# A change to a kernel

A Trainium2 kernel in raw Bass. Each change is traced through the code before it is run; then its result is given, and at the end why.

## The kernel

This version passes the check below. Parts that the changes do not touch are left out, as marked.

~~~python
from contextlib import ExitStack
import concourse.bass as bass
from concourse import mybir
ALU = mybir.AluOpType
ACT = mybir.ActivationFunctionType
AX = mybir.AxisListType
F32 = mybir.dt.float32
BF16 = mybir.dt.bfloat16
F16 = mybir.dt.float16
class Steps:
    def __init__(self, engine, semaphore):
        self.engine, self.semaphore, self.base, self.count = engine, semaphore, 0, 0
    def mark(self, instruction):
        instruction.then_inc(self.semaphore, 1)
        self.count += 1
        return self.count
    def wait(self, mark):
        self.engine.wait_ge(self.semaphore, self.base + mark)
def metaformer_block(nc, x, Wq, Wk, Wv, Wp, bp, lif_w, Wg, W1, b1, W2, b2, out):
    T, B, N, C = x.shape
    TB = T * B
    E, _, HID = W1.shape
# ... lines 23 to 38 stand in the diff
            return ctx.enter_context(nc.sbuf_tensor(name, shape, dt))
# ... lines 40 to 92 stand in the diff
        ffn_in = sem("ffn_in")
        consts = sem("consts")
        dve = sem("dve_step")
        actst = sem("act_step")
        pools = sem("pool_step")
        lw_exp = sem("lw_exp")
        sg_ready = sem("sg_ready")
        w_turned = sem("w_turned")
        w_ready = sem("w_ready")
        wp_split = sem("wp_split")
        var_ready = sem("var_ready")
        std_ready = sem("std_ready")
# ... lines 105 to 126 stand in the diff
        logits_done = sem("logits_done")
        gate_in = sem("gate_in")
        gate_exp = sem("gate_exp")
        score_ready = sem("score_ready")
        up_done = sem("up_done")
        gelu_done = sem("gelu_done")
        down_done = sem("down_done")
        y_added = sem("y_added")
# ... lines 135 to 141 stand in the diff
                sp.dma_start(X[:, R * g:R * g + R, :], x_v[:, R * g:R * g + R, :]).then_inc(x_in[g], 16)
            sp.dma_start(W1_s[:], W1.rearrange("e c h -> c e h")).then_inc(ffn_in, 16)
            sp.dma_start(W2_s[:], W2.rearrange("e (b h) c -> h e b c", h=128)).then_inc(ffn_in, 16)
            sp.dma_start(b1r[:], b1.rearrange("e (b h) -> (e b) h", h=128)).then_inc(ffn_in, 16)
            sp.dma_start(b2b[:], b2.rearrange("e c -> (e c)").partition_broadcast(128)
                         .rearrange("p (e c) -> p e c", c=C)).then_inc(ffn_in, 16)
            for g in range(G):
                sp.wait_ge(x_in[g], 16)
                sp.sem_inc(x_ready, 1)
            for g in range(G):
                sp.wait_ge(out_ready, g + 1)
                sp.dma_start(out_v[:, R * g:R * g + R, :], X[:, R * g:R * g + R, :]).then_inc(stored, 16)
            sp.wait_ge(stored, 16 * G)
        @block.gpsimd
# ... lines 156 to 171 stand in the diff
            m = steps.mark(m1)
            steps.wait(m)
            pool.affine_select(out=mask[:], in_=mask[:], compare_op=ALU.is_ge, fill=0.0, base=D - 1,
# ... lines 175 to 194 stand in the diff
                for i, w in enumerate((Wq, Wk, Wv, Wp)):
                    act.dma_start(wrow[:, i, :], w).then_inc(w_in, 16)
                act.dma_start(lw[:], lif_w.partition_broadcast(128)).then_inc(w_in, 16)
                act.dma_start(bp_c[:], bp.rearrange("(c a) -> c a", a=1)).then_inc(w_in, 16)
                act.dma_start(Wg_s[:], Wg).then_inc(w_in, 16)
            act.wait_ge(w_in, 16 * 7)
            nc.scalar.activation(sg[:], lw[:], ACT.Exp, scale=-1.0).then_inc(lw_exp, 1)
# ... lines 202 to 266 stand in the diff
            for g in range(G):
                for c0, c1 in CUTS:
                    for e in range(E):
                        for hb in range(HB):
# ... lines 271 to 277 stand in the diff
        @block.vector
        def _(v):
            steps = Steps(v, dve)
            do = steps.mark
            do(v.memset(lneps1[:], LN1_EPS))
            do(v.memset(lneps2[:], LN2_EPS))
            def chain(ins):
                steps.wait(do(ins))
            v.wait_ge(lw_exp, 1)
            chain(v.tensor_scalar(osg[:], sg[:], 1.0, None, ALU.add))
            chain(v.reciprocal(sg[:], osg[:]))
# ... lines 289 to 388 stand in the diff
            ex = gt[:, 1]
            chain(v.tensor_reduce(g1[:, 1, :], ex, AX.X, ALU.add))
            def first_largest(src, m, hit):
                chain(v.tensor_reduce(m, src, AX.X, ALU.max))
                chain(v.tensor_tensor(gt[:, 2], src, bc(m), ALU.is_equal))
                chain(v.tensor_tensor(gt[:, 2], gt[:, 2], rk, ALU.mult))
                chain(v.tensor_reduce(g1[:, 5, :], gt[:, 2], AX.X, ALU.max))
                chain(v.tensor_tensor(hit, gt[:, 2], bc(g1[:, 5, :]), ALU.is_equal))
            first_largest(ex, g1[:, 2, :], gt[:, 3])
            chain(v.scalar_tensor_tensor(gt[:, 4], gt[:, 3], -2.0, ex, ALU.mult, ALU.add))
            first_largest(gt[:, 4], g1[:, 3, :], gt[:, 5])
            chain(v.tensor_tensor(g1[:, 2, :], g1[:, 2, :], g1[:, 3, :], ALU.add))
            chain(v.scalar_tensor_tensor(g1[:, 2, :], g1[:, 1, :], GATE_EPS, g1[:, 2, :], ALU.mult, ALU.add))
            chain(v.reciprocal(g1[:, 4, :], g1[:, 2, :]))
            chain(v.tensor_tensor(gt[:, 3], gt[:, 3], gt[:, 5], ALU.add))
            chain(v.tensor_tensor(gt[:, 4], gt[:, 3], ex, ALU.mult))
            chain(v.tensor_tensor(score[:], gt[:, 4], bc(g1[:, 4, :]), ALU.mult))
            v.wait_ge(ffn_in, 16 * 4)
            v.wait_ge(w_turned, 2)
            v.tensor_copy(b1c[:], PS[:, 1, 0:E * HB]).then_inc(score_ready, 1)
            v.wait_ge(xn_ready, 2 * G)
            k = 0
            for g in range(G):
# ... lines 412 to 425 stand in the diff
                        steps.wait(m)
                        v.sem_inc(y_added, 1)
                        k += 1
                v.sem_inc(out_ready, 1)
        @block.tensor
        def _(pe):
            pe.wait_ge(consts, NCONST)
            pe.wait_ge(w_in, 16 * 7)
            for i in range(4):
# ... lines 435 to 557 stand in the diff
                                      start=(hb == 0), stop=(hb == HB - 1))
                m.then_inc(down_done, 1)
            pe.wait_ge(score_ready, 1)
            items = [(g, c0, c1, e) for g in range(G) for c0, c1 in CUTS for e in range(E)]
            for k, it in enumerate(items):
                up(k, *it)
                if k:
                    down(k - 1, *items[k - 1])
            down(len(items) - 1, *items[-1])
_INS = ["x", "L0_conv_Wq", "L0_conv_Wk", "L0_conv_Wv", "L0_conv_Wp", "L0_conv_bp", "lif_w", "L0_ffn_Wg",
        "L0_ffn_W1", "L0_ffn_b1", "L0_ffn_W2", "L0_ffn_b2"]
def kernel(**inputs):
    import numpy as np
    import concourse.bacc as bacc
    from concourse import mybir as mb
    from concourse.bass_utils import run_bass_kernel_spmd
    lifs = [np.reshape(inputs[f"L0_conv_{n}"], (1,)) for n in ("wq", "wk", "wv", "wa", "wp")]
    inputs = {**inputs, "lif_w": np.concatenate(lifs)}
    nc = bacc.Bacc("TRN2", target_bir_lowering=False, num_devices=1)
    arrays, args = {}, []
    for name in _INS:
        a = np.ascontiguousarray(inputs[name])
        arrays[f"in_{name}"] = a
        args.append(nc.dram_tensor(f"in_{name}", a.shape, mb.dt.from_np(a.dtype), kind="ExternalInput").ap())
    out = nc.dram_tensor("out", inputs["x"].shape, mb.dt.float32, kind="ExternalOutput").ap()
# ... lines 583 to 585 left out
~~~

## The check

Each version is built for the chip and then run in the instruction-level simulator with its race detector on. The run must end, and the outputs must be finite and agree with the reference within bounds. A version can fail by a data race, a semaphore race, a deadlock, NaN or inf, wrong values, a read of memory that it has not written, or a refusal by the build. The simulator fills memory that was never written with NaN and refuses most reads of bytes that still belong to an earlier tile. The race detector takes semaphore waits and drains, with what follows from them, as order. Queue order serves between TensorE's matmuls and transposes, except in the row-tile case below; on another engine it does not order a compute instruction's write after an earlier compute instruction's read, whatever the distance. It also counts as data races, when nothing orders them, two engines on one PSUM bank and 32-partition quadrant, reads included; two matmuls from different row tiles of one tiling mode into one bank and quadrant; and two Pool instructions in which different Q7 cores both read or both write the same 16 partitions, the cores being counted from each operand's start partition. A wait on an engine's compute instruction covers its earlier compute instructions. Most reads of SBUF or PSUM bytes last written under another tensor's name are refused, padding included.

## Change 1, to the kernel above

~~~diff
--- before.py
+++ after.py
@@ -23,16 +23,54 @@
     HB = HID // 128
     HEADS = 8
     D = C // HEADS
-    R = 7
-    G = N // R
     NPAD = 64
     PAIRS = TB // 2
     LN1_EPS, LN2_EPS, GATE_EPS = 1e-6, 1e-5, 1e-6
-    assert C == 128 and TB == 128 and HID % 128 == 0 and N % R == 0 and N <= NPAD
+    TOK = TB * N
+    TILES = TOK // 128
+    R = 7
+    G = TILES // R
+    SB = 8
+    BLOCKS = TB // SB
+    BC = SB * N
+    LAG = 7
+    SLOTS = BLOCKS + LAG
+    assert C == 128 and TB == 128 and HID % 128 == 0 and TOK % (128 * R) == 0 and N <= NPAD and BC <= 512
     W = R * 128
-    CUTS = [(0, 512), (512, W)]
-    x_v = x.rearrange("t b n c -> (t b) n c")
-    out_v = out.rearrange("t b n c -> (t b) n c")
+    CUTS = [(0, 4), (4, R)]
+    BT = BLOCKS // T
+    x_v = x.rearrange("t b n c -> (t b n) c").rearrange("(k p) c -> p k c", p=128)
+    out_v = out.rearrange("t b n c -> (t b n) c").rearrange("(k p) c -> p k c", p=128)
+    def norm1_block(g):
+        return W * g // BC
+    def norm2_block(g):
+        return (W * (g + 1) - 1) // BC
+    norm1_slot = {g: norm1_block(g) - 3 for g in range(G)}
+    norm2_slot = {g: norm2_block(g) + LAG + 1 for g in range(G)}
+    END = max(norm2_slot.values()) + 2
+    def ring_items(slot):
+        got = []
+        for g in range(G):
+            if (norm1_slot[g] + 1 if norm1_slot[g] > -1 else -1) == slot:
+                got += [("turn", 0, g, c) for c in range(2)]
+        if slot + 1 < BLOCKS:
+            got += [("qkv", w, slot + 1, 0) for w in range(3)]
+        if 0 <= slot + 1 - LAG < BLOCKS:
+            got.append(("qkv", 3, slot + 1 - LAG, 0))
+        for g in range(G):
+            if norm2_slot[g] + 1 == slot:
+                got += [("turn", 1, g, c) for c in range(2)]
+        return got
+    def norms(slot):
+        return ([(0, g) for g in range(G) if max(norm1_slot[g], -1) == slot]
+                + [(1, g) for g in range(G) if norm2_slot[g] == slot])
+    norm_order = [x for s in range(-1, END) for x in norms(s)]
+    norm_rank = {x: i for i, x in enumerate(norm_order)}
+    item_rank, ring = {}, {}
+    for s in range(-1, END):
+        ring[s] = ring_items(s)
+        for it in ring[s]:
+            item_rank[it] = len(item_rank)
     ctx = ExitStack()
     with ctx:
         def sb(name, shape, dt=F32):
@@ -40,53 +78,54 @@
         def sem(name):
             return ctx.enter_context(nc.semaphore(name))
         PS = ctx.enter_context(nc.psum_tensor("PS", [128, 8, 512], F32))
-        def banks(b, n, cols):
-            return PS[:, b:b + n, :].rearrange("p b c -> p (b c)")[:, 0:cols]
-        X = sb("X", [128, N, C])
+        RING, KVT_BANK, KV_BANK, Y_BANK, PERM_BANK = 0, 2, 3, 5, 7
+        X = sb("X", [128, TILES, C])
         XD = sb("XD", [128, R, C])
         XN = sb("XN", [128, R, C])
-        xT = sb("xT", [128, N, TB])
-        spikes = sb("spikes", [128, 3, TB, NPAD], BF16)
-        H = [sb(f"H{i}", [128, 3, W]) for i in range(2)]
-        V = sb("V", [128, 3 * R, B])
-        KT = [sb(f"KT{i}", [128, 4, 128], BF16) for i in range(2)]
-        VT = [sb(f"VT{i}", [128, 4, 128], BF16) for i in range(2)]
+        xT = sb("xT", [128, TOK])
+        spikes = [sb(f"spikes{i}", [128, 3, SB, NPAD], BF16) for i in range(2)]
+        H = [sb(f"H{i}", [128, SB, 4, N]) for i in range(3)]
+        U = sb("U", [128, 4, N])
+        VV = sb("VV", [128, 4, N])
+        OM = sb("OM", [128, 4, N])
+        KVT = [sb(f"KVT{i}", [128, 2, 4, 128], BF16) for i in range(2)]
         KV = [sb(f"KV{i}", [128, 4, 2, 128], BF16) for i in range(2)]
         Y = sb("Y", [128, C, PAIRS], F16)
-        ysp = [sb(f"ysp{i}", [128, W], BF16) for i in range(2)]
-        osp = [sb(f"osp{i}", [128, W], BF16) for i in range(2)]
+        HY = sb("HY", [128, N, B])
+        VY = sb("VY", [128, N, B])
+        ysp = [sb(f"ysp{i}", [128, B, N], BF16) for i in range(2)]
+        osp = sb("osp", [128, TOK], BF16)
         shift = sb("shift", [128, 2, 304], F16)
         mask = sb("mask", [128, HEADS, D])
         identf = sb("identf", [128, 128])
         identb = sb("identb", [128, 128], BF16)
-        ones = H[1][:, 0, 0:608].rearrange("p (a b) -> p a b", a=2)
-        wrow = H[1][:, 1, 0:512].rearrange("p (a b) -> p a b", a=4)
+        ones = HY[:].rearrange("p n b -> p (n b)")[:, 0:608].rearrange("p (a b) -> p a b", a=2)
+        wrow = HY[:].rearrange("p n b -> p (n b)")[:, 608:1120].rearrange("p (a b) -> p a b", a=4)
         wT = sb("wT", [128, 4, C])
         wpT = sb("wpT", [128, 3, C], BF16)
-        wres = sb("wres", [128, 2, C])
+        wres = VY[:].rearrange("p n b -> p (n b)")[:, 0:2 * C].rearrange("p (a b) -> p a b", a=2)
         bp_c = sb("bp_c", [128, 1])
         bsg = sb("bsg", [128, 1])
         lw = sb("lw", [128, 5])
         sg = sb("sg", [128, 5])
         osg = sb("osg", [128, 5])
-        stats = sb("stats", [128, N, 6])
-        ln = sb("ln", [128, 6, N])
-        mean, rstd = ln[:, 0, :], ln[:, 5, :]
+        stats = sb("stats", [128, TILES, 6])
+        ln = sb("ln", [128, 2, 6, TILES])
         Wg_s = sb("Wg_s", [128, E])
         W1_s = sb("W1_s", [128, E, HID])
         W2_s = sb("W2_s", [128, E, HB, C])
         b1r = sb("b1r", [E * HB, 128])
         b1c = sb("b1c", [128, E * HB])
         b2b = sb("b2b", [128, E, C])
-        g1 = sb("g1", [128, 6, N])
+        g1 = sb("g1", [128, 6, TILES])
         rank = sb("rank", [128, E])
-        score = sb("score", [128, N, E])
+        score = sb("score", [128, TILES, E])
         lneps1 = sb("lneps1", [128, 1])
         lneps2 = sb("lneps2", [128, 1])
-        free = spikes[:].rearrange("p w t n -> p (w t n)").bitcast(F32)
+        free = Y[:].rearrange("p c n -> p (c n)").bitcast(F32)
         hid = [free[:, i * HB * 512:(i + 1) * HB * 512].rearrange("p (b c) -> p b c", b=HB) for i in range(2)]
-        gt = free[:, 4096:4096 + 6 * N * E].rearrange("p (k n e) -> p k n e", k=6, e=E)
-        XD2 = free[:, 8192:9216].rearrange("p (k a c) -> p k a c", k=2, c=C)
+        gt = osp[:].bitcast(F32)[:, 0:6 * TILES * E].rearrange("p (k n e) -> p k n e", k=6, e=E)
+        XD2 = H[0][:].rearrange("p s w n -> p (s w n)")[:, 0:1024].rearrange("p (k a c) -> p k a c", k=2, c=C)
         x_in = [sem(f"x_in{g}") for g in range(G)]
         x_ready = sem("x_ready")
         w_in = sem("w_in")
@@ -105,22 +144,19 @@
         rstd_ready = sem("rstd_ready")
         xn_ready = sem("xn_ready")
         xt_turned = sem("xt_turned")
-        xt_copied = sem("xt_copied")
-        qkv_done = sem("qkv_done")
-        qkv_copied = sem("qkv_copied")
-        h_used = sem("h_used")
+        ring_done = sem("ring_done")
+        ring_copied = sem("ring_copied")
+        block_done = sem("block_done")
         kvt_turned = sem("kvt_turned")
-        kt_copied = sem("kt_copied")
-        vt_copied = sem("vt_copied")
+        kvt_copied = sem("kvt_copied")
         kv_done = sem("kv_done")
         kv_masked = sem("kv_masked")
         y_done = sem("y_done")
         y_copied = sem("y_copied")
         perm_done = sem("perm_done")
         perm_copied = sem("perm_copied")
+        hy_used = sem("hy_used")
         ysp_ready = sem("ysp_ready")
-        wp_done = sem("wp_done")
-        wp_copied = sem("wp_copied")
         osp_ready = sem("osp_ready")
         osp_turned = sem("osp_turned")
         res_added = sem("res_added")
@@ -135,7 +171,7 @@
         out_ready = sem("out_ready")
         stored = sem("stored")
         block = ctx.enter_context(nc.Block())
-        NW_DMAS = 10
+        PERM = [(n, min(n + 14, N)) for n in range(0, N, 14)]
         @block.sync
         def _(sp):
             for g in range(G):
@@ -156,16 +192,22 @@
         def _(pool):
             steps = Steps(pool, pools)
             steps.mark(pool.memset(ones, 1.0))
-            steps.mark(pool.memset(spikes[:, :, :, N:NPAD], 0.0))
+            steps.mark(pool.memset(spikes[0][:, :, :, N:NPAD], 0.0))
+            steps.mark(pool.memset(spikes[1][:, :, :, N:NPAD], 0.0))
             pool.memset(Y[:], 0.0).then_inc(consts, 1)
-            steps.wait(2)
+            steps.wait(3)
             one = ones[:, 0, 0:128]
             pool.affine_select(out=identf[:], in_=one, compare_op=ALU.is_equal, fill=0.0, base=0,
                                pattern=[[-1, 128]], channel_multiplier=1).then_inc(consts, 1)
             pool.affine_select(out=identb[:], in_=one, compare_op=ALU.is_equal, fill=0.0, base=0,
                                pattern=[[-1, 128]], channel_multiplier=1).then_inc(consts, 1)
             pool.affine_select(out=shift[:], in_=ones, compare_op=ALU.is_equal, fill=0.0, base=127,
-                               pattern=[[-64, 2], [-1, 304]], channel_multiplier=1).then_inc(consts, 1)
+                               pattern=[[-64, 2], [-1, 304]], channel_multiplier=1).then_inc(pools, 1)
+            steps.count += 1
+            steps.wait(steps.count)
+            pool.memset(shift[64:128, 0, :], 0.0).then_inc(consts, 1)
+            pool.memset(shift[0:64, 1, :], 0.0).then_inc(consts, 1)
+            pool.wait_ge(consts, 5)
             m1 = pool.affine_select(out=mask[:], in_=ones[:, 0, 0:128].rearrange("p (h d) -> p h d", d=D),
                                     compare_op=ALU.is_ge, fill=0.0, base=0,
                                     pattern=[[-D, HEADS], [0, D]], channel_multiplier=1)
@@ -175,20 +217,18 @@
                                pattern=[[D, HEADS], [0, D]], channel_multiplier=-1).then_inc(consts, 1)
             pool.iota(rank[:], pattern=[[-1, E]], base=E, channel_multiplier=0,
                       allow_small_or_imprecise_dtypes=True).then_inc(consts, 1)
-            for phase in range(2):
-                pool.wait_ge(rstd_ready, phase + 1)
-                for g in range(G):
-                    rows = X[:, R * g:R * g + R, :]
-                    bc = lambda c: c[:, R * g:R * g + R].unsqueeze(2).to_broadcast([128, R, C])
-                    k = phase * G + g
-                    if k:
-                        pool.wait_ge(xn_ready, k)
-                    m = steps.mark(pool.tensor_tensor(XD[:], rows, bc(mean), ALU.subtract))
-                    steps.wait(m)
-                    if k:
-                        pool.wait_ge(xt_turned, k)
-                    pool.tensor_tensor(XN[:], XD[:], bc(rstd), ALU.mult).then_inc(xn_ready, 1)
-        NCONST = 6
+            for k, (phase, g) in enumerate(norm_order):
+                rows = X[:, R * g:R * g + R, :]
+                bc = lambda row: ln[:, phase, row, R * g:R * g + R].unsqueeze(2).to_broadcast([128, R, C])
+                pool.wait_ge(rstd_ready, k + 1)
+                if k:
+                    pool.wait_ge(xn_ready, k)
+                m = steps.mark(pool.tensor_tensor(XD[:], rows, bc(0), ALU.subtract))
+                steps.wait(m)
+                if k:
+                    pool.wait_ge(xt_turned, k)
+                pool.tensor_tensor(XN[:], XD[:], bc(5), ALU.mult).then_inc(xn_ready, 1)
+        NCONST = 7
         @block.scalar
         def _(act):
             with nc.allow_non_contiguous_dma(reason="a column of biases"):
@@ -202,65 +242,69 @@
             act.wait_ge(w_turned, 1)
             nc.scalar.activation(wT[:].rearrange("p a c -> p (a c)"), PS[:, 0, :], ACT.Copy).then_inc(w_ready, 1)
             act.wait_ge(sg_ready, 1)
-            def spread(phase, eps):
-                act.wait_ge(var_ready, phase + 1)
-                nc.scalar.activation(ln[:, 4, :], ln[:, 3, :], ACT.Sqrt, bias=eps, scale=1.0 / C).then_inc(std_ready, 1)
-            def copy_turned(g, k):
-                act.wait_ge(xt_turned, k + 1)
-                nc.scalar.activation(xT[:, R * g:R * g + R, :].rearrange("p n t -> p (n t)"),
-                                     banks(6, 2, W), ACT.Copy).then_inc(xt_copied, 1)
-            spread(0, lneps1[:])
-            copy_turned(0, 0)
-            for g in range(G):
-                if g + 1 < G:
-                    copy_turned(g + 1, g + 1)
-                if g >= 2:
-                    act.wait_ge(h_used, g - 1)
-                for w in range(3):
-                    act.wait_ge(qkv_done, 3 * g + w + 1)
-                    nc.scalar.activation(H[g % 2][:, w, :], banks(2 * w, 2, W), ACT.Copy,
-                                         scale=sg[:, w:w + 1]).then_inc(qkv_copied, 1)
-            NI = PAIRS // 4
-            def y_copy(i):
-                act.wait_ge(y_done, i + 1)
-                for par in range(2):
-                    rows = slice(64 * par, 64 * par + N)
-                    src = PS[rows, 4:6, :].rearrange("p b (i h c) -> p (b i) h c", i=2, h=2)[:, :, par, :]
-                    nc.scalar.activation(Y[rows, :, 4 * i:4 * i + 4].rearrange("p c i -> p i c"), src,
-                                         ACT.Copy).then_inc(y_copied, 1)
-            for i in range(NI):
-                act.wait_ge(kvt_turned, 2 * i + 2)
+            def spread(phase, g):
+                act.wait_ge(var_ready, norm_rank[phase, g] + 1)
+                cols = slice(R * g, R * g + R)
+                nc.scalar.activation(ln[:, phase, 4, cols], ln[:, phase, 3, cols], ACT.Sqrt,
+                                     bias=(lneps1, lneps2)[phase][:], scale=1.0 / C).then_inc(std_ready, 1)
+            def copy_item(item):
+                kind, w, b, c = item
+                n = item_rank[item]
+                act.wait_ge(ring_done, n + 1)
+                bank = PS[:, RING + n % 2, :]
+                if kind == "turn":
+                    k0, k1 = (R * b + x for x in CUTS[c])
+                    nc.scalar.activation(xT[:, 128 * k0:128 * k1], bank[:, 0:128 * (k1 - k0)],
+                                         ACT.Copy).then_inc(ring_copied, 1)
+                    return
+                slot = b + (LAG if w == 3 else 0)
+                if slot >= 3:
+                    act.wait_ge(block_done, slot - 2)
+                dst = H[slot % 3][:, :, w, :]
+                src = bank[:, 0:BC].rearrange("p (s n) -> p s n", n=N)
+                if w == 3:
+                    nc.scalar.activation(dst, src, ACT.Identity, scale=sg[:, 4:5],
+                                         bias=bsg[:, 0:1]).then_inc(ring_copied, 1)
+                else:
+                    nc.scalar.activation(dst, src, ACT.Copy, scale=sg[:, w:w + 1]).then_inc(ring_copied, 1)
+            def copy_kvt(i):
+                act.wait_ge(kvt_turned, i + 1)
                 if i >= 2:
                     act.wait_ge(kv_done, i - 1)
-                nc.scalar.activation(VT[i % 2][:].rearrange("p a c -> p (a c)"), PS[:, 1, :],
-                                     ACT.Copy).then_inc(vt_copied, 1)
-                if i:
-                    y_copy(i - 1)
-            y_copy(NI - 1)
-            def copy_perm(g):
-                act.wait_ge(perm_done, g + 1)
-                if g >= 2:
-                    act.wait_ge(ysp_ready, g - 1)
-                for par in range(2):
-                    dst = H[g % 2][:, 0, :].rearrange("p (r a) -> p r a", a=2)[:, :, par]
-                    nc.scalar.activation(dst, PS[:, par, 0:W // 2], ACT.Copy,
-                                         scale=sg[:, 3:4]).then_inc(perm_copied, 1)
-            def copy_wp(g):
-                act.wait_ge(wp_done, g + 1)
-                if g >= 2:
-                    act.wait_ge(osp_ready, g - 1)
-                nc.scalar.activation(H[g % 2][:, 1, :], banks(2, 2, W), ACT.Identity, scale=sg[:, 4:5],
-                                     bias=bsg[:, 0:1]).then_inc(wp_copied, 1)
-            act.wait_ge(h_used, G)
-            for g in range(G + 1):
-                if g < G:
-                    copy_perm(g)
-                if g:
-                    copy_wp(g - 1)
-            spread(1, lneps2[:])
-            act.wait_ge(qkv_done, 3 * G)
-            for g in range(G):
-                copy_turned(g, G + g)
+                nc.scalar.activation(KVT[i % 2][:].rearrange("p w a c -> p (w a c)"), PS[:, KVT_BANK, :].bitcast(BF16),
+                                     ACT.Copy).then_inc(kvt_copied, 1)
+            def copy_y(i):
+                for half in range(2):
+                    act.wait_ge(y_done, 2 * i + half + 1)
+                    for par in range(2):
+                        rows = slice(64 * par, 64 * par + N)
+                        src = PS[rows, Y_BANK + half, :].rearrange("p (i h c) -> p i h c", i=2, h=2)[:, :, par, :]
+                        p0 = 4 * i + 2 * half
+                        nc.scalar.activation(Y[rows, :, p0:p0 + 2].rearrange("p c i -> p i c"), src,
+                                             ACT.Copy, scale=D ** -0.5).then_inc(y_copied, 1)
+            def copy_perm(t):
+                if t:
+                    act.wait_ge(hy_used, t)
+                for c, (n0, n1) in enumerate(PERM):
+                    act.wait_ge(perm_done, len(PERM) * t + c + 1)
+                    k = n1 - n0
+                    src = PS[:, PERM_BANK, 0:k * B].rearrange("p (n h j) -> p n h j", n=k, h=2)
+                    dst = HY[:, n0:n1, :].rearrange("p n (j h) -> p n h j", h=2)
+                    nc.scalar.activation(dst, src, ACT.Copy, scale=sg[:, 3:4]).then_inc(perm_copied, 1)
+            for slot in range(-1, END):
+                if slot < 0:
+                    for x_ in norms(slot):
+                        spread(*x_)
+                for it in ring[slot]:
+                    copy_item(it)
+                if 1 <= slot <= BLOCKS:
+                    copy_kvt(slot - 1)
+                    copy_y(slot - 1)
+                    if slot % BT == 0:
+                        copy_perm(slot // BT - 1)
+                if slot >= 0:
+                    for x_ in norms(slot):
+                        spread(*x_)
             act.wait_ge(gate_in, 1)
             nc.scalar.activation(gt[:, 1], gt[:, 0], ACT.Exp).then_inc(gate_exp, 1)
             k = 0
@@ -271,7 +315,8 @@
                             act.wait_ge(up_done, k + 1)
                             if k >= 2 * HB:
                                 act.wait_ge(down_done, k // HB - 1)
-                            nc.scalar.activation(hid[(k // HB) % 2][:, hb, 0:c1 - c0], PS[:, hb, 0:c1 - c0],
+                            cols = slice(0, 128 * (c1 - c0))
+                            nc.scalar.activation(hid[(k // HB) % 2][:, hb, cols], PS[:, hb, cols],
                                                  ACT.Gelu, bias=b1c[:, e * HB + hb:e * HB + hb + 1]
                                                  ).then_inc(gelu_done, 1)
                             k += 1
@@ -289,100 +334,115 @@
             chain(v.tensor_scalar(osg[:], sg[:], -1.0, 1.0, ALU.mult, ALU.add))
             v.wait_ge(w_in, 16 * 7)
             v.tensor_tensor(bsg[:], bp_c[:], sg[:, 4:5], ALU.mult).then_inc(sg_ready, 1)
-            def ln_math(phase):
-                s = stats[:].rearrange("p n s -> p s n")
-                a = do(v.tensor_tensor(ln[:, 1, :], s[:, 1, :], s[:, 4, :], ALU.subtract))
-                b = do(v.tensor_tensor(ln[:, 0, :], s[:, 1, :], s[:, 4, :], ALU.add))
-                c = do(v.tensor_tensor(ln[:, 2, :], s[:, 2, :], s[:, 5, :], ALU.add))
-                steps.wait(a)
-                d = do(v.tensor_tensor(ln[:, 1, :], ln[:, 1, :], ln[:, 1, :], ALU.mult))
-                steps.wait(d)
-                v.scalar_tensor_tensor(ln[:, 3, :], ln[:, 1, :], C / 4.0, ln[:, 2, :], ALU.mult,
+            def norm_stats(phase, g):
+                for k in range(R * g, R * g + R):
+                    last = do(v.bn_stats(stats[:, k, :], X[:, k, :]))
+                steps.wait(last)
+                s = stats[:, R * g:R * g + R, :].rearrange("p n s -> p s n")
+                l = ln[:, phase, :, R * g:R * g + R]
+                a = do(v.tensor_tensor(l[:, 1, :], s[:, 1, :], s[:, 4, :], ALU.subtract))
+                b = do(v.tensor_tensor(l[:, 0, :], s[:, 1, :], s[:, 4, :], ALU.add))
+                c = do(v.tensor_tensor(l[:, 2, :], s[:, 2, :], s[:, 5, :], ALU.add))
+                steps.wait(c)
+                d = do(v.tensor_tensor(l[:, 1, :], l[:, 1, :], l[:, 1, :], ALU.mult))
+                chain(v.tensor_scalar(l[:, 0, :], l[:, 0, :], 0.5, None, ALU.mult))
+                v.scalar_tensor_tensor(l[:, 3, :], l[:, 1, :], C / 4.0, l[:, 2, :], ALU.mult,
                                        ALU.add).then_inc(var_ready, 1)
-                steps.wait(b)
-                chain(v.tensor_scalar(ln[:, 0, :], ln[:, 0, :], 0.5, None, ALU.mult))
-                v.wait_ge(std_ready, phase + 1)
-                v.reciprocal(ln[:, 5, :], ln[:, 4, :]).then_inc(rstd_ready, 1)
-            for g in range(G):
-                v.wait_ge(x_ready, g + 1)
-                for r in range(R):
-                    last = do(v.bn_stats(stats[:, R * g + r, :], X[:, R * g + r, :]))
-            steps.wait(last)
-            ln_math(0)
+            def norm_spread(phase, g):
+                l = ln[:, phase, :, R * g:R * g + R]
+                v.wait_ge(std_ready, norm_rank[phase, g] + 1)
+                v.reciprocal(l[:, 5, :], l[:, 4, :]).then_inc(rstd_ready, 1)
+            def add_residual(g):
+                v.wait_ge(osp_turned, g + 1)
+                rows = X[:, R * g:R * g + R, :].rearrange("p n c -> p (n c)")
+                v.wait_ge(xn_ready, norm_rank[0, g] + 1)
+                v.tensor_tensor(rows, PS[:, PERM_BANK, :].bitcast(BF16)[:, 0:W], rows,
+                                ALU.add).then_inc(res_added, 1)
+                v.wait_ge(res_added, g + 1)
             v.wait_ge(w_ready, 1)
             WpT = wT[:, 3, :]
             chain(v.tensor_copy(wpT[:, 0, :], WpT))
             chain(v.tensor_tensor(wres[:, 0, :], WpT, wpT[:, 0, :], ALU.subtract))
             chain(v.tensor_copy(wpT[:, 1, :], wres[:, 0, :]))
             chain(v.tensor_tensor(wres[:, 1, :], wres[:, 0, :], wpT[:, 1, :], ALU.subtract))
-            v.tensor_copy(wpT[:, 2, :], wres[:, 1, :]).then_inc(wp_split, 1)
-            def lif(h, rows, parts, out_ap, in_ap, done):
-                hv = h.rearrange("p (r t b) -> p r t b", t=T, b=B)
-                vv = V[:, 0:rows, :]
-                left = None
-                for t in range(T):
-                    if t:
-                        steps.wait(left)
-                        for n, (r0, r1, w) in enumerate(parts):
-                            last = do(v.scalar_tensor_tensor(hv[:, r0:r1, t, :], vv[:, r0:r1, :], osg[:, w:w + 1],
-                                                             hv[:, r0:r1, t, :], ALU.mult, ALU.add))
-                        steps.wait(last)
-                    if t < T - 1:
-                        left = do(v.scalar_tensor_tensor(vv, hv[:, :, t, :], 1.0, hv[:, :, t, :], ALU.is_lt,
-                                                         ALU.mult))
-                return v.tensor_scalar(out_ap, in_ap, 1.0, None, ALU.is_ge).then_inc(done, 1)
-            v.wait_ge(consts, NCONST)
-            for g in range(G):
-                v.wait_ge(qkv_copied, 3 * g + 3)
-                lif(H[g % 2][:].rearrange("p w c -> p (w c)"), 3 * R, [(w * R, w * R + R, w) for w in range(3)],
-                    spikes[:, :, :, R * g:R * g + R].rearrange("p w t n -> p w n t"),
-                    H[g % 2][:].rearrange("p w (n t) -> p w n t", t=TB), h_used)
-            NI = PAIRS // 4
+            m = do(v.tensor_copy(wpT[:, 2, :], wres[:, 1, :]))
+            steps.wait(m)
+            do(v.memset(OM[:], 1.0))
+            do(v.memset(U[:], 0.0))
+            steps.wait(steps.count)
+            for w, col in enumerate((0, 1, 2, 4)):
+                do(v.tensor_scalar(OM[:, w, :], OM[:, w, :], osg[:, col:col + 1], None, ALU.mult))
+            v.memset(VY[:], 0.0).then_inc(wp_split, 1)
+            steps.wait(steps.count)
             def mask_kv(i):
                 v.wait_ge(kv_done, i + 1)
                 if i >= 2:
-                    v.wait_ge(y_done, i - 1)
-                src = PS[:, 2:4, :].rearrange("p h (i c) -> p h i c", i=4)
+                    v.wait_ge(y_done, 2 * i - 2)
+                src = PS[:, KV_BANK:KV_BANK + 2, :].rearrange("p h (i c) -> p h i c", i=4)
                 dst = KV[i % 2][:].rearrange("p i h c -> p h i c")
                 mb = mask[:].rearrange("p h d -> p (h d)").unsqueeze(1).to_broadcast([128, 8, 128])
                 mb = mb.rearrange("p (h i) c -> p h i c", h=2)
                 v.tensor_tensor(dst, src, mb, ALU.mult).then_inc(kv_masked, 1)
-            for i in range(NI):
-                v.wait_ge(kvt_turned, 2 * i + 1)
-                if i >= 2:
-                    v.wait_ge(kv_done, i - 1)
-                v.tensor_copy(KT[i % 2][:].rearrange("p a c -> p (a c)"), PS[:, 0, :]).then_inc(kt_copied, 1)
-                if i:
-                    mask_kv(i - 1)
-            mask_kv(NI - 1)
-            for g in range(G + 2):
-                if g < G:
-                    v.wait_ge(perm_copied, 2 * g + 2)
-                    if g >= 2:
-                        v.wait_ge(wp_done, g - 1)
-                    lif(H[g % 2][:, 0, :], R, [(0, R, 3)], ysp[g % 2][:], H[g % 2][:, 0, :], ysp_ready)
-                if 1 <= g <= G:
-                    v.wait_ge(wp_copied, g)
-                    if g >= 3:
-                        v.wait_ge(osp_turned, g - 2)
-                    lif(H[(g - 1) % 2][:, 1, :], R, [(0, R, 4)], osp[(g - 1) % 2][:], H[(g - 1) % 2][:, 1, :],
-                        osp_ready)
-                if g >= 2:
-                    k = g - 2
-                    v.wait_ge(osp_turned, k + 1)
-                    rows = X[:, R * k:R * k + R, :].rearrange("p n c -> p (n c)")
-                    m = v.tensor_tensor(rows, PS[:, 4, :].bitcast(BF16)[:, 0:W], rows, ALU.add)
-                    m.then_inc(res_added, 1)
-                    v.wait_ge(res_added, k + 1)
-                    for r in range(R):
-                        last = do(v.bn_stats(stats[:, R * k + r, :], X[:, R * k + r, :]))
-            steps.wait(last)
-            v.wait_ge(xn_ready, G)
-            ln_math(1)
-            bc = lambda a: a.unsqueeze(2).to_broadcast([128, N, E])
+            def y_lif(t):
+                v.wait_ge(perm_copied, len(PERM) * (t + 1))
+                if t >= 2:
+                    v.wait_ge(ring_done, item_rank["qkv", 3, BT * (t - 1) - 1, 0] + 1)
+                flat = lambda a: a[:].rearrange("p n b -> p (n b)")
+                chain(v.scalar_tensor_tensor(flat(HY), flat(VY), osg[:, 3:4], flat(HY), ALU.mult, ALU.add))
+                v.tensor_scalar(ysp[t % 2][:].rearrange("p b n -> p n b"), HY[:], 1.0, None,
+                                ALU.is_ge).then_inc(ysp_ready, 1)
+                v.scalar_tensor_tensor(flat(VY), flat(HY), 1.0, flat(HY), ALU.is_lt, ALU.mult).then_inc(hy_used, 1)
+                v.wait_ge(hy_used, t + 1)
+            v.wait_ge(consts, NCONST)
+            for slot in range(-1, END):
+                if 0 <= slot < SLOTS:
+                    lo = 0 if slot < BLOCKS else 3
+                    hi = 4 if slot >= LAG else 3
+                    h, cur = H[slot % 3], slice(lo, hi)
+                    last = ("qkv", 3, slot - LAG, 0) if slot >= LAG else ("qkv", 2, slot, 0)
+                    v.wait_ge(ring_copied, item_rank[last] + 1)
+                    for st in range(SB):
+                        flat = lambda a: a.rearrange("p w n -> p (w n)")
+                        m = do(v.tensor_tensor(flat(h[:, st, cur, :]), flat(U[:, cur, :]), flat(h[:, st, cur, :]),
+                                               ALU.add))
+                        if st == 3 and 1 <= slot <= BLOCKS:
+                            mask_kv(slot - 1)
+                        steps.wait(m)
+                        m = do(v.scalar_tensor_tensor(flat(VV[:, cur, :]), flat(h[:, st, cur, :]), 1.0,
+                                                      flat(h[:, st, cur, :]), ALU.is_lt, ALU.mult))
+                        steps.wait(m)
+                        m = do(v.tensor_tensor(flat(U[:, cur, :]), flat(VV[:, cur, :]), flat(OM[:, cur, :]), ALU.mult))
+                        if st == 5:
+                            if slot % BT == 1 and 0 < slot // BT <= T:
+                                y_lif(slot // BT - 1)
+                        steps.wait(m)
+                    if slot < BLOCKS:
+                        if slot >= 2:
+                            v.wait_ge(y_done, 2 * (slot - 1))
+                        out_s = spikes[slot % 2][:, :, :, 0:N]
+                        m = v.tensor_scalar(out_s, h[:, :, 0:3, :].rearrange("p s w n -> p w s n"), 1.0, None,
+                                            ALU.is_ge)
+                        m.then_inc(block_done, 1)
+                    if slot >= LAG:
+                        ob = slot - LAG
+                        m = v.tensor_scalar(osp[:, BC * ob:BC * ob + BC].rearrange("p (s n) -> p s n", n=N),
+                                            h[:, :, 3, :], 1.0, None, ALU.is_ge)
+                        m.then_inc(osp_ready, 1)
+                        if slot >= BLOCKS:
+                            v.wait_ge(osp_ready, ob + 1)
+                            v.sem_inc(block_done, 1)
+                for phase, g in norms(slot):
+                    if phase == 0:
+                        v.wait_ge(x_ready, g + 1)
+                    else:
+                        add_residual(g)
+                    norm_stats(phase, g)
+                for x_ in norms(slot):
+                    norm_spread(*x_)
+            bc = lambda a: a.unsqueeze(2).to_broadcast([128, TILES, E])
             v.wait_ge(logits_done, 1)
-            lg = PS[:, 0, 0:N * E].rearrange("p (n e) -> p n e", e=E)
-            rk = rank[:].unsqueeze(1).to_broadcast([128, N, E])
+            lg = PS[:, 0, 0:TILES * E].rearrange("p (n e) -> p n e", e=E)
+            rk = rank[:].unsqueeze(1).to_broadcast([128, TILES, E])
             chain(v.tensor_reduce(g1[:, 0, :], lg, AX.X, ALU.max))
             v.tensor_tensor(gt[:, 0], lg, bc(g1[:, 0, :]), ALU.subtract).then_inc(gate_in, 1)
             v.wait_ge(gate_exp, 1)
@@ -412,14 +472,14 @@
                 for c0, c1 in CUTS:
                     for e in range(E):
                         v.wait_ge(down_done, k + 1)
-                        for c in range((c1 - c0) // 128):
-                            n = R * g + c0 // 128 + c
+                        for c in range(c1 - c0):
+                            n = R * g + c0 + c
                             sc = score[:, n, e:e + 1]
                             m = do(v.scalar_tensor_tensor(XD2[:, k % 2, c, :], b2b[:, e, :], sc, X[:, n, :],
                                                           ALU.mult, ALU.add))
                         steps.wait(m)
-                        for c in range((c1 - c0) // 128):
-                            n = R * g + c0 // 128 + c
+                        for c in range(c1 - c0):
+                            n = R * g + c0 + c
                             sc = score[:, n, e:e + 1]
                             m = do(v.scalar_tensor_tensor(X[:, n, :], PS[:, 4 + k % 2, c * 128:c * 128 + 128], sc,
                                                           XD2[:, k % 2, c, :], ALU.mult, ALU.add))
@@ -435,123 +495,129 @@
                 m = pe.transpose(PS[:, 0, i * 128:i * 128 + 128], wrow[:, i, :], identf[:])
             m.then_inc(w_turned, 1)
             pe.wait_ge(w_ready, 1)
-            def turn(k):
-                pe.wait_ge(xn_ready, k + 1)
-                if k:
-                    pe.wait_ge(xt_copied, k)
-                for r in range(R):
-                    m = pe.transpose(banks(6, 2, W)[:, r * 128:r * 128 + 128], XN[:, r, :], identf[:])
-                m.then_inc(xt_turned, 1)
-            turn(0)
-            for g in range(G):
-                if g + 1 < G:
-                    turn(g + 1)
-                pe.wait_ge(xt_copied, g + 1)
-                for w in range(3):
-                    if g:
-                        pe.wait_ge(qkv_copied, 3 * (g - 1) + w + 1)
-                    src = xT[:, R * g:R * g + R, :].rearrange("p n t -> p (n t)")
-                    for c0, c1 in CUTS:
-                        m = pe.matmul(banks(2 * w, 2, W)[:, c0:c1], wT[:, w, :], src[:, c0:c1], start=True,
-                                      stop=True)
-                    m.then_inc(qkv_done, 1)
-            NI = PAIRS // 4
+            def ring_item(item):
+                kind, w, b, c = item
+                n = item_rank[item]
+                bank = PS[:, RING + n % 2, :]
+                if n >= 2:
+                    pe.wait_ge(ring_copied, n - 1)
+                if kind == "turn":
+                    k0, k1 = CUTS[c]
+                    pe.wait_ge(xn_ready, norm_rank[w, b] + 1)
+                    for r in range(k0, k1):
+                        m = pe.transpose(bank[:, (r - k0) * 128:(r - k0) * 128 + 128], XN[:, r, :], identf[:])
+                    m.then_inc(ring_done, 1)
+                    if c:
+                        pe.wait_ge(ring_done, n + 1)
+                        pe.sem_inc(xt_turned, 1)
+                elif w < 3:
+                    g = (BC * (b + 1) - 1) // W
+                    pe.wait_ge(ring_copied, item_rank["turn", 0, g, 1] + 1)
+                    pe.matmul(bank[:, 0:BC], wT[:, w, :], xT[:, BC * b:BC * b + BC], start=True,
+                              stop=True).then_inc(ring_done, 1)
+                else:
+                    t = b // BT
+                    pe.wait_ge(ysp_ready, t + 1)
+                    src = ysp[t % 2][:, SB * (b % BT):SB * (b % BT) + SB, :].rearrange("p b n -> p (b n)")
+                    for part in range(3):
+                        m = pe.matmul(bank[:, 0:BC], wpT[:, part, :], src, start=(part == 0), stop=(part == 2))
+                    m.then_inc(ring_done, 1)
             def pair(w, p):
-                return spikes[:, w, 2 * p:2 * p + 2, :].rearrange("p h n -> p (h n)")
+                p *= 2
+                return spikes[p // SB % 2][:, w, p % SB:p % SB + 2, :].rearrange("p h n -> p (h n)")
             def turn_kv(i):
-                for bank, w, copied in ((0, 1, kt_copied), (1, 2, vt_copied)):
-                    if i:
-                        pe.wait_ge(copied, i)
+                pe.wait_ge(block_done, i + 1)
+                if i:
+                    pe.wait_ge(kvt_copied, i)
+                bank = PS[:, KVT_BANK, :].bitcast(BF16)
+                for w in range(2):
                     for a in range(4):
-                        m = pe.matmul(PS[:, bank, a * 128:a * 128 + 128], pair(w, 4 * i + a), identb[:],
-                                      start=True, stop=True)
-                    m.then_inc(kvt_turned, 1)
+                        k = (w * 4 + a) * 128
+                        m = pe.transpose(bank[:, k:k + 128], pair(1 + w, 4 * i + a), identb[:])
+                m.then_inc(kvt_turned, 1)
             def key_value(i):
-                pe.wait_ge(kt_copied, i + 1)
-                pe.wait_ge(vt_copied, i + 1)
+                pe.wait_ge(kvt_copied, i + 1)
                 if i:
                     pe.wait_ge(kv_masked, i)
                 for a in range(4):
                     for par in range(2):
                         rows = slice(64 * par, 64 * par + N)
-                        m = pe.matmul(PS[:, 2 + par, a * 128:a * 128 + 128], KT[i % 2][rows, a, :],
-                                      VT[i % 2][rows, a, :], start=True, stop=True)
+                        m = pe.matmul(PS[:, KV_BANK + par, a * 128:a * 128 + 128], KVT[i % 2][rows, 0, a, :],
+                                      KVT[i % 2][rows, 1, a, :], start=True, stop=True)
                 m.then_inc(kv_done, 1)
             def query(i):
                 pe.wait_ge(kv_masked, i + 1)
-                if i:
-                    pe.wait_ge(y_copied, 2 * i)
-                for a in range(4):
-                    m = pe.matmul(PS[:, 4 + a // 2, (a % 2) * 256:(a % 2) * 256 + 256], pair(0, 4 * i + a),
-                                  KV[i % 2][:, a, :, :].rearrange("p h c -> p (h c)"), start=True, stop=True)
-                m.then_inc(y_done, 1)
-            pe.wait_ge(h_used, G)
-            turn_kv(0)
-            for i in range(NI):
-                if i + 1 < NI:
-                    turn_kv(i + 1)
-                key_value(i)
-                if i:
-                    query(i - 1)
-            query(NI - 1)
-            def permute(g):
-                if g:
-                    pe.wait_ge(perm_copied, 2 * g)
-                for par in range(2):
-                    for r in range(R):
-                        n = R * g + r
+                for half in range(2):
+                    if i:
+                        pe.wait_ge(y_copied, 4 * (i - 1) + 2 * half + 2)
+                    for a in range(2):
+                        m = pe.matmul(PS[:, Y_BANK + half, a * 256:a * 256 + 256], pair(0, 4 * i + 2 * half + a),
+                                      KV[i % 2][:, 2 * half + a, :, :].rearrange("p h c -> p (h c)"), start=True,
+                                      stop=True)
+                    m.then_inc(y_done, 1)
+            perm_bank_users = [0, 0]
+            def permute(t):
+                pe.wait_ge(y_copied, 4 * BT * (t + 1))
+                if perm_bank_users[1]:
+                    pe.wait_ge(res_added, perm_bank_users[1])
+                for n0, n1 in PERM:
+                    if perm_bank_users[0]:
+                        pe.wait_ge(perm_copied, perm_bank_users[0])
+                    perm_bank_users[0] += 1
+                    for n in range(n0, n1):
                         chans = range(128 * n // N, (128 * n + 127) // N + 1)
-                        for ch in chans:
-                            s = N * ch - 128 * n
-                            m = pe.matmul(PS[:, par, r * PAIRS:(r + 1) * PAIRS], shift[:, par, 127 - s:255 - s],
-                                          Y[:, ch, :], start=(ch == chans[0]), stop=(ch == chans[-1]))
-                m.then_inc(perm_done, 1)
-            def project(g):
-                pe.wait_ge(ysp_ready, g + 1)
-                if g:
-                    pe.wait_ge(wp_copied, g)
-                for c0, c1 in CUTS:
-                    for part in range(3):
-                        m = pe.matmul(banks(2, 2, W)[:, c0:c1], wpT[:, part, :], ysp[g % 2][:, c0:c1],
-                                      start=(part == 0), stop=(part == 2))
-                m.then_inc(wp_done, 1)
+                        for par in range(2):
+                            col = ((n - n0) * 2 + par) * (B // 2)
+                            for ch in chans:
+                                s = N * ch - 128 * n
+                                m = pe.matmul(PS[:, PERM_BANK, col:col + B // 2],
+                                              shift[:, par, 127 - s:255 - s],
+                                              Y[:, ch, t * B // 2:(t + 1) * B // 2], start=(ch == chans[0]),
+                                              stop=(ch == chans[-1]))
+                    m.then_inc(perm_done, 1)
             def turn_out(g):
-                pe.wait_ge(osp_ready, g + 1)
-                if g:
-                    pe.wait_ge(res_added, g)
+                pe.wait_ge(osp_ready, norm2_block(g) + 1)
+                if perm_bank_users[0]:
+                    pe.wait_ge(perm_copied, perm_bank_users[0])
+                if perm_bank_users[1]:
+                    pe.wait_ge(res_added, perm_bank_users[1])
+                perm_bank_users[1] += 1
                 for r in range(R):
-                    m = pe.transpose(PS[:, 4, :].bitcast(BF16)[:, r * 128:r * 128 + 128],
-                                     osp[g % 2][:, r * 128:r * 128 + 128], identb[:])
+                    k = R * g + r
+                    m = pe.transpose(PS[:, PERM_BANK, :].bitcast(BF16)[:, r * 128:r * 128 + 128],
+                                     osp[:, k * 128:k * 128 + 128], identb[:])
                 m.then_inc(osp_turned, 1)
-            pe.wait_ge(y_copied, 2 * NI)
             pe.wait_ge(wp_split, 1)
-            for g in range(G + 2):
-                if g < G:
-                    permute(g)
-                if 1 <= g <= G:
-                    project(g - 1)
-                if g >= 2:
-                    turn_out(g - 2)
+            for slot in range(-1, END):
+                for phase, g in norms(slot):
+                    if phase:
+                        turn_out(g)
+                for it in ring[slot]:
+                    ring_item(it)
+                if 1 <= slot <= BLOCKS:
+                    turn_kv(slot - 1)
+                    key_value(slot - 1)
+                    query(slot - 1)
+                    if slot % BT == 0:
+                        permute(slot // BT - 1)
             pe.wait_ge(ffn_in, 16 * 4)
+            pe.wait_ge(ring_copied, len(item_rank))
             pe.transpose(PS[:, 1, 0:E * HB], b1r[:], identf[0:E * HB, 0:E * HB]).then_inc(w_turned, 1)
-            for g in range(G):
-                turn(G + g)
-            pe.wait_ge(xt_copied, 2 * G)
-            for n in range(N):
-                m = pe.matmul(PS[:, 0, n * E:n * E + E], xT[:, n, :], Wg_s[:], start=True, stop=True)
+            for n in range(TILES):
+                m = pe.matmul(PS[:, 0, n * E:n * E + E], xT[:, n * 128:n * 128 + 128], Wg_s[:], start=True, stop=True)
             m.then_inc(logits_done, 1)
             def up(k, g, c0, c1, e):
-                src = xT[:, R * g:R * g + R, :].rearrange("p n t -> p (n t)")[:, c0:c1]
+                src = xT[:, 128 * (R * g + c0):128 * (R * g + c1)]
                 for hb in range(HB):
                     if k:
                         pe.wait_ge(gelu_done, HB * (k - 1) + hb + 1)
-                    pe.matmul(PS[:, hb, 0:c1 - c0], W1_s[:, e, hb * 128:hb * 128 + 128], src, start=True,
+                    pe.matmul(PS[:, hb, 0:128 * (c1 - c0)], W1_s[:, e, hb * 128:hb * 128 + 128], src, start=True,
                               stop=True).then_inc(up_done, 1)
             def down(k, g, c0, c1, e):
                 pe.wait_ge(gelu_done, HB * (k + 1))
                 if k >= 2:
                     pe.wait_ge(y_added, k - 1)
-                for c in range((c1 - c0) // 128):
+                for c in range(c1 - c0):
                     for hb in range(HB):
                         m = pe.matmul(PS[:, 4 + k % 2, c * 128:c * 128 + 128],
                                       hid[k % 2][:, hb, c * 128:c * 128 + 128], W2_s[:, e, hb, :],
~~~

### Trace

1. Hunks in order.
 - Constants: tiles become 128 flat tokens; blocks, slots, `ring_items`, `norms` appear.
 - Buffers: `ones`/`wrow` move into HY, `wres` into VY, `hid` into Y, `gt` into `osp`, `XD2` into H[0]; PSUM gets ring banks 0-1, 2 (KVT), 3-4 (KV), 5-6 (Y), 7 (permute and turn-out).
 - Semaphores: `ring_done`, `ring_copied`, `block_done`, `kvt_copied`, `hy_used` replace others.
 - Pool: two spike memsets, two shift memsets, NCONST 7, one normalization loop.
 - Scalar, Vector, Tensor: one slot loop each; the FFN counts cuts in tiles.

2. Sizes. Shapes are not printed; N=49, T=4, B=32, HB=4 fit the asserts and the lag. TOK=6272, TILES=49, G=7, BLOCKS=16, BC=392, SLOTS=23, BT=4. Phase 0 norm slots are -3,-1,1,3,6,8,10; phase 1 slots 10,12,14,17,19,21,23; END=25. `hid` needs 2*4*512=4096 floats and Y holds 128*64*2/4=4096. `gt` needs 294E of 3136. XD2 needs 1024 of 1568. The printed tensors sum to about 170 KiB for E=4, well below 208 KiB.

3. Pool start. Are the consts waits sound? Y, identf, identb and two shift memsets give 5 for `pool.wait_ge(consts, 5)`; mask and rank give 7. `shift[64:128, 0, :]` is written by cores 0-3 on partitions that cores 4-7 wrote in the affine_select; `steps.wait(steps.count)` stands between. The second memset uses partitions 0-63. Closed.

4. Aliases. `wrow` and `ones` share HY with disjoint columns; PE waits `consts` and `w_in` before use, and HY is rewritten only after `perm_done`. VY is cleared after the last wres reader, by `steps.wait(m)`. U and OM are covered by `steps.wait(steps.count)`. Every alias keeps its tensor's name.

5. Ring order. Item n uses bank n%2 and PE waits `ring_copied >= n-1`, so item n-2 has been copied. Bank 0 first held the weight transposes; `w_ready` covers that. Block 4 needs tokens up to 1959, tile group 2, turned in ring[2], with block 4 in ring[3]. Block 9 needs group 4, turned in 7, used in 8; block 13 needs group 6, turned in 11, used in 12. Turns follow `norm_order`, also at slot 10 where (0,6) precedes (1,0). XN reuse waits `xt_turned`, raised only after both cuts.

6. H reuse. Act writes H[slot%3] after `block_done >= slot-2`. For slots 7-15 the increment sits on the spike instruction, while the osp instruction after it still reads plane 3. Can the next "qkv 3" copy overtake that read? That item is in ring[slot+2]; PE passed `query(slot)` first, which waited on `mask_kv(slot)`, issued by Vector in slot+1 after the osp read. A wait on that instruction covers the read, and Act then waits `ring_done`. For slot >= 16, `v.wait_ge(osp_ready, ob + 1)` precedes `sem_inc`. No race.

7. Spikes and attention. Slot s rewrites spikes[s%2] after `y_done >= 2(s-1)`, the end of query(s-2). KVT reuse waits `kv_done >= i-1`; KV reuse waits `y_done >= 2i-2`. Banks 5 and 6 are reused after `4(i-1)+2half+2`: 2 and 4 at i=1. Row tiles at partitions 0 and 64 write separate banks 3 and 4. The eight bf16 transposes have even unit-step runs and fill 2048 bytes, one bank.

8. Bank 7. Each permute chunk is at most 14*32=448 columns, its groups close before the next start, and the next chunk waits `perm_copied`. At slot 12, turn_out(1) comes before permute(2), which waits `res_added >= 2`. Vector gives that at the end of slot 12 before it waits for `std_ready`; Act then passes copy_perm(2), whose `hy_used >= 2` came at slot 9, and spreads. No cycle.

9. Lag. y_lif(t) runs in slot 4t+5; the first consumer, block 4t, is in ring[4t+6]. perm_copied for t comes from slot 4t+4. ysp reuse at t=2 waits for block 3's item, in ring[9], and y_lif(2) is in slot 13. The last, y_lif(3), is in slot 17, still below 23. turn_out(6) in slot 23 needs osp block 15, made in slot 22.

10. Vector steps. h, VV and U are separated by `steps.wait(m)` each time. In `norm_stats`, the chain on row 0 also covers d. `add_residual` waits `xn_ready` before overwriting X, so Pool's earlier read is safe. The ending overwrites PS bank 0 only after all `ring_copied`; `up` waits `score_ready`.

11. Values. The removed lif carried state over t with B states: `hv[:, :, t, :]`. The new q, k, v and final loops carry U over successive (t, b) rows, 128 steps, while y_lif keeps t. `scale=D ** -0.5` is also new. Are these wrong values? The arithmetic certainly differs, but the reference body is not printed.

12. The old permute gives evidence. At n=0, ch=0, s=0, par=0 the old shift maps p=64..112 to output rows 64..112, so odd-row data leaks into the even result. The new halves `pool.memset(shift[64:128, 0, :], 0.0)` and its pair remove that. The old kernel passed despite this leak, so either the check barely sees Y or Y is mostly zero. The leak fix, the attention scale and the two kinds of recurrence look like a return to reference arithmetic; this does not settle the recurrence, which stays the main doubt.

13. Tail. Norm and FFN token order match in X, xT, score and out_v. `up` slices 128*(Rg+c0), and the loops count tiles consistently.

14. Weighing. No unordered access, cycle or unwritten read was found. The riskiest new access is the plane-3 overwrite of H after an early block_done, closed by `pe.wait_ge(kv_masked, i + 1)` in query. The remaining doubt is the flat recurrence. A pass is the forecast.

Verdict before the run: it passes the check (chance of passing: 69 in 100).

### Result

The version passed the check.

## Why change 1 passed

A near version failed with a data race:

~~~text
RaceCondition: Single-core race (core 0)
READ(ln) without proper synchronization with prior op WRITE(ln) which is DVE instruction #27, but this READ is only synchronized with DVE instructions through #26.
Prior Instruction I-2032 : DVE TensorTensor out=[dt.float32@ln_set:[[588, 128], [1, 7]]] in=[dt.float32@stats_set+1:[[294, 128], [6, 7]], dt.float32@stats_set+4:[[294, 128], [6, 7]]] op=AluOpType.add  update:S[dve_step]++1
[cut]
~~~

From that version to this one:

~~~diff
--- before.py
+++ after.py
@@ -52,5 +52,5 @@
         got = []
         for g in range(G):
-            if max(norm1_block(g) - 1, -1) == slot:
+            if (norm1_slot[g] + 1 if norm1_slot[g] > -1 else -1) == slot:
                 got += [("turn", 0, g, c) for c in range(2)]
         if slot + 1 < BLOCKS:
@@ -293,6 +293,7 @@
                     nc.scalar.activation(dst, src, ACT.Copy, scale=sg[:, 3:4]).then_inc(perm_copied, 1)
             for slot in range(-1, END):
-                for x_ in norms(slot):
-                    spread(*x_)
+                if slot < 0:
+                    for x_ in norms(slot):
+                        spread(*x_)
                 for it in ring[slot]:
                     copy_item(it)
@@ -302,4 +303,7 @@
                     if slot % BT == 0:
                         copy_perm(slot // BT - 1)
+                if slot >= 0:
+                    for x_ in norms(slot):
+                        spread(*x_)
             act.wait_ge(gate_in, 1)
             nc.scalar.activation(gt[:, 1], gt[:, 0], ACT.Exp).then_inc(gate_exp, 1)
@@ -340,5 +344,5 @@
                 b = do(v.tensor_tensor(l[:, 0, :], s[:, 1, :], s[:, 4, :], ALU.add))
                 c = do(v.tensor_tensor(l[:, 2, :], s[:, 2, :], s[:, 5, :], ALU.add))
-                steps.wait(a)
+                steps.wait(c)
                 d = do(v.tensor_tensor(l[:, 1, :], l[:, 1, :], l[:, 1, :], ALU.mult))
                 chain(v.tensor_scalar(l[:, 0, :], l[:, 0, :], 0.5, None, ALU.mult))
~~~

The break lies in `norm_stats`. Instruction `a` writes `l[:, 1, :]`, `b` writes `l[:, 0, :]`, `c` writes `l[:, 2, :]`. The `tensor_scalar` after `d` reads row 0, so it needs a wait that reaches `b`. The line `steps.wait(c)` gives it, since a wait on an engine's compute instruction covers its earlier compute instructions; that rule is in the statement of the check. The following `chain` then covers `d` before `scalar_tensor_tensor` reads row 1.

The near version had `steps.wait(a)`. Its message names the add, DVE instruction #27, writing seven `ln` columns from the start of the tensor, and a read synchronized only through #26. The output is row 0 of phase 0, group 0. Counting all printed Vector instructions, uncounted `bsg` and `VY` ones included, makes `a` #26 and `b` #27. The reader is cut from the message, but the `tensor_scalar` is the only read of row 0 that follows no later wait than `steps.wait(a)`: the Pool read comes behind `rstd_ready`. The other three hunks move turns and spreads and put no wait between `b` and that read. The removed `ln_math` protected the same read with `steps.wait(b)`.

The Trainium skill's Vector engine page says the DRAIN does not make a same-engine read after a write safe, yet that one intervening DVE op removed the measured staleness. Here `c` and `d` intervene, so stale data on a chip is not shown, and was not run.

The trace in hindsight. The decisive wait was missed: step 10 says "the chain on row 0 also covers d", which is true, but never asks what orders that chain's own read of row 0 after `b`. `steps.wait(c)` is not quoted. Its closures elsewhere recount correctly, among them the slots in step 2 and the `query` wait in step 6.

Step 2 guessed its shapes; the message supports 49 tiles, since 588 = 2*6*49 and 294 = 49*6. Step 12 rests on a guess about the reference. The result shows that the flat recurrence and the new scale stay within bounds; it does not show whether they match the reference's arithmetic.

To carry over. When a batched statistics routine is rewritten per group and its waits are merged, check each later read against the particular instruction that wrote its row; a wait on the first of several independent writes does not cover the others.
